# A change to a kernel

A Trainium2 kernel in raw Bass. Each change is traced through the code before it is run; then its result is given, and at the end why.

## The inputs

The reference program's inputs, by name, type and shape:

~~~text
x: float32 [6250, 256]
src: int32 [100000]
dst: int32 [100000]
edge_weight: float32 [100000]
L0_gnn_W: float32 [256, 256]
L0_gnn_b: float32 [256]
L0_mix_Wq: float32 [256, 256]
L0_mix_Wkv: float32 [512, 256]
L0_mix_Wproj: float32 [256, 256]
L0_mix_bproj: float32 [256]
L0_ffn_router_w: float32 [32, 256]
L0_ffn_router_b: float32 [32]
L0_ffn_W1: float32 [32, 256, 64]
L0_ffn_b1: float32 [32, 64]
L0_ffn_W2: float32 [32, 64, 256]
L0_ffn_b2: float32 [32, 256]
L1_gnn_W: float32 [256, 256]
L1_gnn_a_l: float32 [1, 4, 64]
L1_gnn_a_r: float32 [1, 4, 64]
L1_mix_kln_weight: float32 [8, 1, 32]
L1_mix_kln_bias: float32 [8, 1, 32]
L1_mix_vln_weight: float32 [8, 1, 32]
L1_mix_vln_bias: float32 [8, 1, 32]
L1_ffn_gate_w: float32 [256, 16]
L1_ffn_gate_b: float32 [16]
L1_ffn_w1: float32 [16, 256, 512]
L1_ffn_b1: float32 [16, 512]
L1_ffn_w2: float32 [16, 512, 256]
L1_ffn_b2: float32 [16, 256]
L1_ffn_gamma: float32 [256]
L1_ffn_beta: float32 [256]
~~~

## The kernel

This version passes the check below. Parts that the changes do not touch are left out, as marked.

~~~python
from contextlib import ExitStack, contextmanager
import concourse.bass as bass
from concourse import mybir
F32 = mybir.dt.float32
I32 = mybir.dt.int32
U32 = mybir.dt.uint32
BF16 = mybir.dt.bfloat16
F16 = mybir.dt.float16
ALU = mybir.AluOpType
ACT = mybir.ActivationFunctionType
AX_X = mybir.AxisListType.X
RMAX = bass.bass_isa.ReduceOp.max
ds = bass.ds
P = 128
NODES, D, EDGES = 6250, 256, 100000
# ... lines 16 to 36 left out
SPAN = 16
# ... lines 38 to 74 left out
        self.engine, self.sem, self.n, self.i, self.per = engine, sem, 0, None, 0
# ... lines 76 to 80 left out
    def then(self, ins):
        self.add(ins)
        self.settle()
# ... lines 84 to 91 left out
def gps_two_layers(nc, x, src, dst, edge_weight, L0_gnn_W, L0_gnn_b, L0_mix_Wq, L0_mix_Wkv, L0_mix_Wproj,
# ... lines 93 to 96 left out
    with ExitStack() as ctx:
# ... lines 98 to 119 left out
        xres = take(T * D)
        ident, tri, ones, iota = take(P), take(P), take(P), take(P)
        zeros, no_edges = take(P), take(2 * SPAN)
# ... lines 123 to 145 left out
        ps = ctx.enter_context(nc.psum_tensor("ps", [P, 8 * 512], F32))
        def bank(b, width=512, at=0):
            return ps[:, b * 512 + at:b * 512 + at + width]
        def half(b, i, width=D):
            return ps[:, b * 512 + i * 256:b * 512 + i * 256 + width]
        V, G = Steps(nc.vector, sem("dve_step")), Steps(nc.gpsimd, sem("pool_step"))
# ... lines 152 to 166 left out
        def rank_step(dve, b, step, pos, temps):
            key_t, eq, scan, part = temps
            if step == 0:
                V_SORT.then(dve.tensor_scalar(eq, key_t, iota[:, ds(b, 1)], None, ALU.is_equal))
# ... lines 171 to 272 left out
        def slot_experts(dve, E, m, slot_e):
            counts, place, n = m["counts"], m["place"], slot_e.shape[1]
            tiles, of = [P, min(n, P), E], place[:, 0:n]
            for s0 in range(0, n, T):
                s1 = min(s0 + T, n)
                grid = counts[:, 0:(s1 - s0) * E].rearrange("p (s e) -> p s e", e=E)
                V.then(dve.tensor_tensor(grid, iota[:, s0:s1].unsqueeze(2).to_broadcast([P, s1 - s0, E]),
# ... lines 280 to 495 left out
        with nc.Block() as block:
# ... lines 497 to 540 left out
            def _(pool):
                G.add(pool.memset(ident, 0.0))
                G.add(pool.memset(tri, 1.0))
                pool.iota(iota_i, [[1, P]], base=0, channel_multiplier=0).then_inc(kc, 1)
                pool.iota(lane_i, [[0, 1]], base=0, channel_multiplier=1).then_inc(kc, 1)
# ... lines 546 to 550 left out
                pool.iota(vv["vid_i"], [[P, VT]], base=0, channel_multiplier=1).then_inc(vis_back, 1)
# ... lines 552 to 568 left out
            def _(act):
# ... lines 570 to 581 left out
                for c in range(LOOPS):
                    act.wait_ge(tp_done, c + 2)
                    act.copy(group7(xres, c), psA).then_inc(xt_done, 2)
# ... lines 585 to 654 left out
            def _(dve):
# ... lines 656 to 660 left out
                dve.memset(zeros, 0.0).then_inc(z_in, 1)
# ... lines 662 to 672 left out
                V.add(dve.tensor_copy(iota, iota_i))
# ... lines 674 to 676 left out
                V.add(dve.tensor_scalar(edge_hi, iota[:, 0:BUCKETS], float(P), P - 0.5, ALU.mult, ALU.add))
# ... lines 678 to 764 left out
                def weighted_hot(g, u):
                    n = g * U + u
                    dve.tensor_scalar(hot_w[:, g % 2, u, :], iota, v_loc[:, n:n + 1], v_w[:, n:n + 1],
# ... lines 768 to 810 left out
                def rank_src(b, step):
                    V.settle()
                    if step == 0:
                        V.add(dve.tensor_scalar(eq_s, key_s, iota[:, b:b + 1], None, ALU.is_equal))
# ... lines 815 to 821 left out
                def sort_keys(step):
# ... lines 823 to 845 left out
                    else:
                        V.add(dve.tensor_copy(iota_n, iota[:, 0:SLOTS_S]))
                        V.then(dve.tensor_copy(iota_c, iota.unsqueeze(2).to_broadcast([P, P, GS])))
# ... lines 849 to 863 left out
                def side_work(g, u):
# ... lines 865 to 916 left out
                    if 0 <= i < T and u == 2:
                        dve.wait_ge(mix_ps, i + 1)
                        dve.wait_ge(x_back, (i + 1) * 16)
                        dve.tensor_tensor(tile_of(xres, i), x_ring[i % 3], bank(7, D), ALU.add).then_inc(mix_add, 1)
# ... lines 921 to 929 left out
            def _(pe):
# ... lines 931 to 954 left out
                def project(c):
# ... lines 956 to 958 left out
                    for i in LATE:
                        if i == 0 and c + 1 < LOOPS:
                            pe.wait_ge(xt_done, c * 2 + 4)
                        for k in range(KD):
                            at = (c * B + i) * D + k * P
                            last = pe.matmul(half(0, B + i), xres[:, at:at + P], w0[:, k * D:(k + 1) * D],
# ... lines 965 to 978 left out
                pe.matmul(psC, zeros, v_ring[:, 0, :, :].rearrange("p k n -> p (k n)"), start=True, stop=False,
                          skip_group_check=True)
                pe.wait_ge(edges_ready, 1)
                def keys_values(i):
                    if i >= 2:
                        pe.wait_ge(kv_read, i - 1)
                    for k in range(KD):
                        last = pe.matmul(bank(4 + i % 2), tile_of(xres, i)[:, k * P:(k + 1) * P],
# ... lines 987 to 994 left out
                def queries(i):
                    if i:
                        pe.wait_ge(q_read, i)
                    for o in range(KD):
                        for k in range(KD):
                            last = pe.matmul(bank(4, P, o * P), wqT[:, k * D + o * P:k * D + (o + 1) * P],
                                             tile_of(xres, i)[:, k * P:(k + 1) * P], start=(k == 0), stop=(k == KD - 1))
# ... lines 1002 to 1169 left out
        def mask_padding(dve):
            last = xres[:, (T - 1) * D:]
# ... lines 1172 to 1176 left out
        def moments_of(dve, c):
            for i in group_tiles(c):
                V.add(dve.bn_stats(stats[:, i * 6:(i + 1) * 6], xres[:, i * D:(i + 1) * D]))
# ... lines 1180 to 1203 left out
        def edge_blocks(dve, step):
# ... lines 1205 to 1220 left out
            elif step == 1:
# ... lines 1222 to 1228 left out
                V.then(dve.tensor_scalar(part_at, iota[:, 0:PARTS_S], float(BLK_COLS * P), float(TABLE), ALU.mult,
                                         ALU.add))
                V.then(dve.tensor_tensor(hop3[:, :, T - 1], part_at, to3[:, :, T - 1], ALU.subtract))
                V.then(dve.tensor_scalar(block_id, iota[:, 0:BLK_COLS], float(P), lane, ALU.mult, ALU.add))
# ... lines 1233 to 1260 left out
        with nc.Block() as block:
# ... lines 1262 to 1289 left out
            def _(act):
# ... lines 1291 to 1298 left out
                for c in range(LOOPS):
# ... lines 1300 to 1302 left out
                    for i in group_tiles(c):
                        last = act.activation(xn_tile(i), xres[:, i * D:(i + 1) * D], ACT.Identity, bias=nmr[:, i:i + 1],
# ... lines 1305 to 1317 left out
            def _(dve):
                def layer0_sum(c):
                    got = acc3[:, c * B:(c + 1) * B, 0:D]
                    a = xres[:, c * B * D:(c + 1) * B * D].rearrange("p (i d) -> p i d", d=D)
# ... lines 1322 to 1358 left out
                V.add(dve.tensor_scalar(rev, iota[:, 0:E0], -1.0, float(E0), ALU.mult, ALU.add))
# ... lines 1360 to 1372 left out
                V.add(dve.tensor_copy(iota_s, iota))
# ... lines 1374 to 1379 left out
                V.then(dve.tensor_copy(iota_l, iota.unsqueeze(2).to_broadcast([P, P, SC0])))
# ... lines 1381 to 1553 left out
        with nc.Block() as block:
# ... lines 1555 to 1564 left out
            def _(pool):
                pool.iota(vv["vid_i"], [[P, VT]], base=0, channel_multiplier=1).then_inc(vis_back, 1)
# ... lines 1567 to 1590 left out
            def _(act):
                def normalise_part(c, k, parts):
# ... lines 1593 to 1598 left out
                    for i in tiles:
                        last = act.activation(xn7[c % 2][:, (i - c * B) * D:(i - c * B + 1) * D],
                                              xres[:, i * D:(i + 1) * D], ACT.Identity, bias=nmr_l[:, i:i + 1],
# ... lines 1602 to 1645 left out
            def _(dve):
                def layer0_out(c):
                    dve.wait_ge(gather_done[3 + c % 2], GD_B[3 + c % 2] + (c // 2 + 1) * B * 16)
                    a = xres[:, c * B * D:(c + 1) * B * D]
# ... lines 1650 to 1718 left out
                for k in range(KD):
                    m, at = kvm[:, k * P:(k + 1) * P], slice(k * P, (k + 1) * P)
                    t = kv_t[:, at]
                    V.add(dve.scalar_tensor_tensor(m, psC[:, k * (P + 1):k * (P + 1) + P], wk_c[:, k:k + 1],
                                                   wv_b[:, at], ALU.mult, ALU.mult))
                    V.then(dve.tensor_tensor(t, bank(6, P, k * P), wv_b[:, at], ALU.mult))
                    V.then(dve.scalar_tensor_tensor(m, bv_b[:, at], kcol[:, k:k + 1], m, ALU.mult, ALU.add))
                    V.then(dve.scalar_tensor_tensor(m, t, bk_c[:, k:k + 1], m, ALU.mult, ALU.add))
                    V.then(dve.scalar_tensor_tensor(m, bv_b[:, at], kcol[:, KD + k:KD + k + 1], m, ALU.mult, ALU.add))
                    V.then(dve.scalar_tensor_tensor(m, m, 1.0 / NODES, blk, ALU.mult, ALU.mult))
                    last = dve.tensor_tensor(m, m, ident, ALU.add)
                last.then_inc(kvm_done, 1)
            @block.tensor
            def _(pe):
                def flip(u):
                    pe.wait_ge(xn_done, 2 * LOOPS + unit_tiles(u)[-1] // B + 1)
                    if u >= 2:
                        pe.wait_ge(xt_done, XT_L + u - 1)
                    for n, i in enumerate(unit_tiles(u)):
                        c = i // B
                        for k in range(KD):
                            at = (i - c * B) * D + k * P
                            last = pe.transpose(bank(u % 2, P, n * D + k * P), xn7[c % 2][:, at:at + P], ident)
                    last.then_inc(tp_done, 1)
                def project(i):
                    if i >= 3:
                        pe.wait_ge(h_sb, LOOPS + i - 2)
                    for k in range(KD):
                        last = pe.matmul(bank(2 + i % 3, ROW1), xt_tile(i)[:, k * P:(k + 1) * P],
                                         g1_w[:, k * ROW1:(k + 1) * ROW1], start=(k == 0), stop=(k == KD - 1))
                    last.then_inc(h_ps, 1)
                def gram_sums(c):
                    pe.wait_ge(z_done, c + 2)
                    for i in range(B):
                        for k in range(KD):
                            last = pe.matmul(psC[:, k * (P + 1):(k + 1) * (P + 1)], z7v[:, i, k, 0:P], z7v[:, i, k, :],
                                             start=False, stop=False, skip_group_check=True)
                    last.then_inc(gram, 1)
                def visit_flips(js):
                    cols = vv["cols"].rearrange("p (v f e) -> p v f e", v=VT, f=2)
                    for j in js:
                        pe.wait_ge(vis_cols, (VT + j + 1) * 2)
                        for f in range(2):
                            last = pe.transpose(visit_bank(j)[:, f * P:(f + 1) * P], cols[:, j, f, :], ident)
                        last.then_inc(vis_ps, 1)
                pe.wait_ge(z_done, 1)
                pe.matmul(psC, zeros, z7[:, 0:KD * (P + 1)], start=True, stop=False, skip_group_check=True)
                pe.sem_inc(gram, 1)
                flip(0)
                for c in range(LOOPS):
                    for u in range(SLOT_AT[c], SLOT_AT[c + 1]):
                        if u + 1 < UNITS:
                            flip(u + 1)
                        pe.wait_ge(xt_done, XT_L + u + 1)
                        for i in unit_tiles(u):
                            project(i)
                    if c:
                        gram_sums(c - 1)
                gram_sums(LOOPS - 1)
                visit_flips(range(4))
                pe.wait_ge(vis_kept, VT + 1)
                visit_flips(range(4, VT))
                pe.wait_ge(s_done, 1)
                for k in range(KD):
                    last = pe.matmul(bank(6, P, k * P), s_bc[:, k * P:(k + 1) * P], ident, start=True, stop=True)
                last.then_inc(s_ps, 1)
        SLOT_W = U * ROW1
        rows = [arena[:, at:at + SLOT_W].rearrange("p (u w) -> p u w", u=U)
                for at in (arena_words - KD * P - SLOT_W, *(XNT + n * SLOT_W for n in range(R - 1)))]
        assert XNT + (R - 1) * SLOT_W <= ACC
        scratch(ACC + BUCKETS * ACC_W)
        hot_b = [take(U * P // 2).bitcast(BF16) for _ in range(2)]
        hot_t = take(U * P // 2).bitcast(BF16)
        ident_b = take(P // 2).bitcast(BF16)
        lc = take(BUCKETS * 2 * GH)
        lc_parts = take(BUCKETS * PARTS * 2 * GH // 2).bitcast(BF16)
        look = take(U * 2 * GH).rearrange("p (u w) -> p u w", u=U)
        r_max, r_rows = take(GH), take(GH * P)
        score = take(U * GH).rearrange("p (u h) -> p u h", u=U)
        assert place["at"] <= FREE
# ... lines 1799 to 1805 stand in the diff
        rows_done = gather_done[0:R]
        ROWS_BEFORE = GD_C[0:R]
        SUMS_BEFORE, ADDS_BEFORE = NVIS + 2 * U, NVIS + GNN0_BANKS
        lcp = lc_parts.rearrange("p (t q w) -> p t q w", q=PARTS, w=2 * GH)
        LW = PARTS * 2 * GH
        ZERO_W = 100
        assert BUCKETS * ACC_W % ZERO_W == 0
        (rm_done, rm_ps, lc_done, hots_done, hott_ps, hott_done, look_ps, score_done, ex_done, msg_done,
         hot_done32, den_in) = (
            sem(n) for n in ("rm_done rm_ps lc_done hots_done hott_ps hott_done look_ps score_done ex_done "
                             "msg_done hot_done32 den_in").split())
        with nc.Block() as block:
            @block.gpsimd
            def _(pool):
                for n in range(NVIS1):
                    r, u = n // U % R, n % U
                    if n % HALF_U == 0:
                        if n >= R * U:
                            pool.wait_ge(gnn_ps, n + (SUMS_BEFORE + HALF_U))
                        elif n % U == 0 and r:
                            pool.wait_ge(mx_ps, -(-r * SLOT_W // (B * D)))
                        pool.sem_inc(dma_turn, 1)
                    gather_row(pool, rows[r][:, u, :], ROW1, v_idx[:, n:n + 1], h1_table, rows_done[r])
            @block.scalar
            def _(act):
                def keep_hot(g):
                    act.wait_ge(hott_ps, g + 1)
                    act.copy(hot_t, bank(0, U * P // 2).bitcast(BF16)).then_inc(hott_done, 1)
                def widen_hot(g, b):
                    act.wait_ge(hots_done, g + 1)
                    act.copy(hot[:, b, :, :].rearrange("p u n -> p (u n)"), hot_b[b]).then_inc(hot_done32, 1)
                def weigh(g, r):
                    act.wait_ge(score_done, g + 1)
                    act.activation(ex_ps, score, ACT.Exp, scale=-1.0).then_inc(ex_done, 1)
                    act.activation(rows[r][:, :, D:D + GH], score, ACT.Exp, scale=-1.0).then_inc(den_in, 1)
                act.copy(acc.rearrange("p (a b) -> p a b", b=ZERO_W), zeros[:, 0:ZERO_W].unsqueeze(1).to_broadcast(
                    [P, BUCKETS * ACC_W // ZERO_W, ZERO_W])).then_inc(edges_ready, 1)
                for g in range(2):
                    keep_hot(g)
                    widen_hot(g, g)
                weigh(0, 0)
                for g in range(GROUPS1):
                    if g + 1 < GROUPS1:
                        weigh(g + 1, (g + 1) % R)
                    if g + 2 < GROUPS1:
                        keep_hot(g + 2)
                        act.wait_ge(gnn_ps, g * U + (SUMS_BEFORE + (R + 1) * U))
                        widen_hot(g + 2, g % 2)
            @block.vector
            def _(dve):
                V.then(dve.tensor_reduce(r_max, rl3[:, 0:T, 0:GH].rearrange("p t h -> p h t"), AX_X, ALU.max))
                dve.tensor_copy(r_rows.rearrange("p (h n) -> p h n", h=GH),
                                r_max.unsqueeze(2).to_broadcast([P, GH, P])).then_inc(rm_done, 1)
                dve.wait_ge(rm_ps, 1)
                V.then(dve.tensor_reduce(r_max, bank(7, GH * P).rearrange("p (h n) -> p h n", h=GH), AX_X, ALU.max))
                dve.sem_inc(rm_done, 1)
                V.then(dve.memset(lc, 0.0))
                V.add(dve.tensor_copy(lc3[:, 0:T, 0:GH], rl3[:, 0:T, GH:]))
                bound = lc3[:, 0:T, GH:]
                V.then(dve.tensor_tensor(bound, rl3[:, 0:T, GH:], r_max.unsqueeze(1).to_broadcast([P, T, GH]), ALU.add))
                V.then(dve.scalar_tensor_tensor(bound, bound, ALPHA, bound, ALU.mult, ALU.max))
                V.then(dve.tensor_scalar(bound, bound, -LIFT - OTHER, None, ALU.add))
                for q in range(PARTS):
                    V.then(dve.tensor_copy(lcp[:, :, q, :], lc3))
                    if q + 1 < PARTS:
                        V.then(dve.tensor_tensor(lc3, lc3, lcp[:, :, q, :], ALU.subtract))
                V.then(dve.tensor_copy(ident_b, ident))
                dve.sem_inc(lc_done, 1)
                dve.sem_inc(gnn_add, GNN1_BANKS)
                def one_hot(g, b, lanes):
                    wide = [P, U, P]
                    dve.tensor_tensor(hot_b[b].rearrange("p (u n) -> p u n", u=U), lanes.unsqueeze(1).to_broadcast(wide),
                                      v_loc[:, ds(g * U, U)].unsqueeze(2).to_broadcast(wide), ALU.is_equal
                                      ).then_inc(hots_done, 1)
                def attend(g, stage):
                    r, b = g % R, g % 2
                    if stage == 0:
                        dve.wait_ge(rows_done[r], g // R * (16 * U) + (ROWS_BEFORE[r] + 16 * U))
                        dve.wait_ge(look_ps, g + 1)
                        V.add(dve.tensor_reduce(look, bank(2 + b, U * LW).rearrange(
                            "p (u q w) -> p u w q", u=U, q=PARTS), AX_X, ALU.add))
                    elif stage == 1:
                        V.settle()
                        V.add(dve.tensor_tensor(score, look[:, :, 0:GH], rows[r][:, :, D:D + GH], ALU.add))
                    elif stage == 2:
                        V.settle()
                        V.add(dve.scalar_tensor_tensor(score, score, ALPHA, score, ALU.mult, ALU.max))
                    elif stage == 3:
                        V.settle()
                        dve.scalar_tensor_tensor(score, look[:, :, GH:], OTHER, score, ALU.add, ALU.subtract
                                                 ).then_inc(score_done, 1)
# ... lines 1897 to 1903 stand in the diff
                        msg = rows[r][:, q:q + HALF_U, 0:D].rearrange("p u (h f) -> p u h f", h=GH)
                        ex = ex_ps[:, q:q + HALF_U, :].unsqueeze(3).to_broadcast([P, HALF_U, GH, GF])
                        dve.tensor_tensor(msg, msg, ex, ALU.mult).then_inc(msg_done, 1)
                STAGES = 7
                for g in range(2):
                    one_hot(g, g, iota)
                for c in range(LOOPS):
                    dve.wait_ge(mx_ps, c + 1)
# ... lines 1912 to 1918 stand in the diff
                for g in range(GROUPS1):
                    tiles = load_tiles(dve, g * U)
                    for u in range(U):
                        add_sums(dve, g * U + u, tiles[u], ACC_W, 4 + (g * U + u) % GNN1_BANKS, SUMS_BEFORE + R * U,
                                 ADDS_BEFORE + GNN1_BANKS)
                        if u >= U - STAGES and g + 1 < GROUPS1:
                            attend(g + 1, u - (U - STAGES))
                dve.wait_ge(gnn_add, NVIS + NVIS1 + GNN0_BANKS + GNN1_BANKS)
            @block.tensor
            def _(pe):
                pe.wait_ge(rm_done, 1)
                for h in range(GH):
                    last = pe.transpose(bank(7, P, h * P), r_rows[:, h * P:(h + 1) * P], ident)
                last.then_inc(rm_ps, 1)
                for c in range(LOOPS):
                    if c == 1:
                        pe.wait_ge(rm_done, 2)
                    if c >= 2:
                        pe.wait_ge(mx_add, c - 1)
                    for n, i in enumerate(group_tiles(c)):
                        for k in range(KD):
                            last = pe.matmul(half(4 * (c % 2), n)[:, k * P:(k + 1) * P],
                                             xt_tile(i)[:, k * P:(k + 1) * P], kvm[:, k * P:(k + 1) * P],
                                             start=True, stop=True)
                    last.then_inc(mx_ps, 1)
                pe.wait_ge(lc_done, 1)
                pe.wait_ge(mx_add, LOOPS)
                pe.sem_inc(gnn_ps, R * U)
                def flip_hot(g, b):
                    pe.wait_ge(hots_done, g + 1)
                    for u in range(U):
                        last = pe.transpose(bank(0, P // 2, u * P // 2).bitcast(BF16), hot_b[b][:, u * P:(u + 1) * P],
                                            ident_b)
                    last.then_inc(hott_ps, 1)
                def look_up(g, b):
                    tiles = load_tiles(pe, g * U)
                    pe.wait_ge(hott_done, g + 1)
                    for u in range(U):
                        last = pe.matmul(bank(2 + b, LW, u * LW), hot_t[:, u * P:(u + 1) * P],
                                         lc_parts[:, ds(tiles[u] * LW, LW)], start=True, stop=True)
                    last.then_inc(look_ps, 1)
                flip_hot(0, 0)
                look_up(0, 0)
                flip_hot(1, 1)
                for g in range(GROUPS1):
                    r, b = g % R, g % 2
                    if g + 1 < GROUPS1:
                        look_up(g + 1, 1 - b)
                    pe.wait_ge(hot_done32, g + 1)
                    pe.wait_ge(den_in, g + 1)
                    for u in range(U):
                        if u % HALF_U == 0:
                            pe.wait_ge(msg_done, g * 2 + (u // HALF_U + 1))
                        if u == HALF_U and g + 2 < GROUPS1:
                            flip_hot(g + 2, b)
# ... lines 1974 to 1979 stand in the diff
        MIX = E1 + 1
        ACC_END = ACC + BUCKETS * ACC_W
        EARLY_W1 = (ACC - W1_AT) // W_E
        EARLY_W2 = (ACC_END + 2 * B * D - W2_AT) // W_E
        scratch(GRAPH, W1_AT)
        top_w = take(K1 * T)
        x_from = take(SLOT_TILES + K1).bitcast(I32)
        y_to = take(SLOT_TILES).bitcast(I32)
        slot_e = take(SLOT_TILES + K1).bitcast(I32)
        b1_t = take(E1 * FB)
        RINGS = place["at"]
        x_in, x_t = [take(D) for _ in range(4)], [take(D) for _ in range(2)]
        w1_ring = [take(W_E) for _ in range(2)]
        h_t = [take(F1) for _ in range(2)]
        y_ring = [take(D) for _ in range(3)]
        beta_b = take(D)
        scratch(RINGS, W1_AT)
        gates, eq, mix_w = take(T * E1), take(T * E1), take(T * MIX)
        picks = take(K1 * T * E1 // 2).bitcast(BF16)
        gw, gate_b, b1_raw, rev = take(KD * E1), take(E1), take(P), take(E1)
        top_v, first = take(K1 * T), take(T)
        pos_i, lane_i, tile_i = (take(K1 * T).bitcast(I32) for _ in range(3))
        lane_f, tile_f = (take(K1 * T // 2).bitcast(F16) for _ in range(2))
        scratch(ACC_END)
        xt2 = [take(B * D) for _ in range(2)]
        memory = choice_memory(K1, E1)
        den7, nmr = take(B * GH), take(T)
        scratch(RINGS, W1_AT)
        SC = 7
        SORT1, SORT_BEFORE = K1 * T // SC, SORT_GROUPS + SORT0
        assert SORT1 * SC == K1 * T
        hot_l = [take(P * SC // 2).bitcast(F16).rearrange("p (n c) -> p n c", c=SC) for _ in range(2)]
        hot_s = [take(SLOT_TILES * SC // 2).bitcast(F16).rearrange("p (c n) -> p c n", c=SC) for _ in range(2)]
        hot_c = [take(SLOT_TILES * SC).bitcast(F16).rearrange("p (c k n) -> p c k n", c=SC, k=2) for _ in range(2)]
        assert place["at"] <= RINGS + 2 * T * E1 + K1 * T * E1 + T * MIX
        scratch(ACC_END + 2 * B * D + K1 * T * E1, ACC_END + 2 * B * D + 2 * K1 * T * E1)
        t7 = arena[:, place["at"]:place["at"] + B * D]
        iota_l = take(P * SC // 2).bitcast(F16).rearrange("p (n c) -> p n c", c=SC)
        iota_s = take(P // 2).bitcast(F16)
        s_code, s_to, s_dump = take(2 * SLOT_TILES), take(SLOT_TILES), take(SLOT_TILES)
        scratch(W1_AT)
        w1_all, w2_all = take(E1 * W_E), take(E1 * W_E)
        xt2v = [a.rearrange("p (i k n) -> p i k n", i=B, k=KD) for a in xt2]
        picks4 = picks.rearrange("p (k t e) -> p k t e", k=K1, e=E1)
        mix3 = mix_w.rearrange("p (t e) -> p t e", e=MIX)
        ld_m2 = block_in[LOOPS - 1]
        b1_ps, tw_in, tw_exp, pick_ps, pick_done, rows_scaled, rows_added = (
            sem(n) for n in "b1_ps tw_in tw_exp pick_ps pick_done rows_scaled rows_added".split())
        CALL3, TP, XT = 3 * LOOPS, 1 + 2 * LOOPS + UNITS, 3 * LOOPS + UNITS
        (in_ps, in_done, m1h_ps, h_done, w1_done, m2h_ps, y_done) = (
            sem(n) for n in "in_ps in_done m1h_ps h_done w1_done m2h_ps y_done".split())
        x_got, y_put = gather_done[0:4], gather_done[4:7]
        AHEAD = 4
        def x_there(s):
            return GD_L[s % AHEAD] + 16 * (s // AHEAD + 1)
        def y_there(s):
            return GD_L[4 + s % 3] + 16 * (s // 3 + 1)
        def fetch1(pool, s):
            pool.indirect_dma_start(x_in[s % AHEAD], None, xn_table,
                                    bass.IndirectOffsetOnAxis(ap=x_from[:, s:s + 1], axis=0)
                                    ).then_inc(x_got[s % AHEAD], 16)
        with nc.Block() as block:
            @block.gpsimd
            def _(pool):
                for c in range(LOOPS):
                    a = xres[:, c * B * D:(c + 1) * B * D].rearrange("p (i d) -> p i d", d=D)
                    pool.wait_ge(rows_scaled, c + 1)
                    pool.tensor_tensor(a, a, acc3[:, c * B:(c + 1) * B, 0:D], ALU.add).then_inc(rows_added, 1)
                pool.wait_ge(pos_done, 3)
                pool.wait_ge(xn_out, (2 * LOOPS + 1) * 16)
                pool.sem_inc(dma_turn, 1)
                for s in range(AHEAD):
                    fetch1(pool, s)
            @block.sync
            def _(sp):
                sp.dma_start(gw.rearrange("p (k e) -> p k e", k=KD),
                             L1_ffn_gate_w.rearrange("(k p) e -> p k e", p=P)).then_inc(ld_m, 16)
                sp.dma_start(gate_b, L1_ffn_gate_b.partition_broadcast(P)).then_inc(ld_m, 16)
                sp.dma_start(b1_raw[0:E1 * FB, :], L1_ffn_b1.rearrange("e (f p) -> (e f) p", p=P)).then_inc(ld_m, 16)
                def load_w1(e):
# ... lines 2060 to 2085 left out
            def _(act):
# ... lines 2087 to 2098 left out
                for c in range(LOOPS):
# ... lines 2100 to 2102 left out
                    for i in group_tiles(c):
                        last = act.activation(xn_tile(i), xres[:, i * D:(i + 1) * D], ACT.Identity, bias=nmr[:, i:i + 1],
# ... lines 2105 to 2118 left out
            def _(dve):
# ... lines 2120 to 2129 left out
                def moments(c):
                    dve.wait_ge(rows_added, c + 1)
                    for i in group_tiles(c):
                        V.add(dve.bn_stats(stats[:, i * 6:(i + 1) * 6], xres[:, i * D:(i + 1) * D]))
# ... lines 2134 to 2187 left out
                V.then(dve.tensor_scalar(rev, iota[:, 0:E1], -1.0, float(E1), ALU.mult, ALU.add))
# ... lines 2189 to 2212 left out
                V.add(dve.tensor_copy(iota_l, iota.unsqueeze(2).to_broadcast([P, P, SC])))
                V.add(dve.tensor_copy(iota_s, iota))
# ... lines 2215 to 2232 left out
                V.then(dve.tensor_scalar(s_dump, iota[:, 0:SLOT_TILES], float(P), lane, ALU.mult, ALU.add))
# ... lines 2234 to 2289 left out
        with nc.Block() as block:
# ... lines 2291 to 2318 left out
            def _(dve):
# ... lines 2320 to 2329 left out
                for s in range(SLOT_TILES):
# ... lines 2331 to 2336 left out
                    if s % B == 3 and s // B < LOOPS:
                        c = s // B
                        a = xres[:, c * B * D:(c + 1) * B * D].rearrange("p (i d) -> p i d", d=D)
# ... lines 2340 to 2397 left out
        with nc.Block() as block:
            @block.sync
            def _(sp):
# ... lines 2401 to 2415 left out
                def store(c):
                    sp.wait_ge(out_done, c + 1)
                    tiles = B if c < LOOPS - 1 else B - 1
                    sp.dma_start(out[c * B * P:(c * B + tiles) * P, :].rearrange("(i p) d -> p i d", p=P),
                                 xres[:, c * B * D:(c * B + tiles) * D].rearrange("p (i d) -> p i d", d=D)
# ... lines 2421 to 2427 left out
                sp.dma_start(out[(T - 1) * P:, :], xres[0:TAIL, (T - 1) * D:]).then_inc(out_st, 16)
                sp.wait_ge(out_st, (LOOPS + 1) * 16)
            @block.scalar
            def _(act):
# ... lines 2432 to 2436 left out
                def plain(c):
# ... lines 2438 to 2440 left out
                    for n, i in enumerate(group_tiles(c)):
                        last = act.activation(half(4, n), xres[:, i * D:(i + 1) * D], ACT.Identity,
# ... lines 2443 to 2462 left out
            def _(dve):
# ... lines 2464 to 2503 left out
                def finish(c):
# ... lines 2505 to 2507 left out
                    a = xres[:, c * B * D:(c + 1) * B * D]
# ... lines 2509 to 2519 left out
            def _(pe):
# ... lines 2521 to 2526 left out
                for b in range(4, 8):
                    pe.matmul(bank(b), zeros, xres[:, 0:512], start=True, stop=True).then_inc(banks_done, 1)
# ... lines 2529 to 2559 left out
~~~

## The check

Each version is built for the chip and then run in the instruction-level simulator with its race detector on. The run must end, and the outputs must be finite and agree with the reference within bounds. A version can fail by a data race, a semaphore race, a deadlock, NaN or inf, wrong values, a read of memory that it has not written, or a refusal by the build. The simulator fills memory that was never written with NaN and refuses most reads of bytes that still belong to an earlier tile.

## Change 1, to the kernel above

~~~diff
--- before.py
+++ after.py
@@ -1799,7 +1799,6 @@
         scratch(FREE)
         hot = take(2 * U * P).rearrange("p (b u n) -> p b u n", b=2, u=U)
         assert place["at"] <= arena_words - KD * P - SLOT_W
-        lanes_ps = bank(7, P)
         ex_ps = bank(1, U * GH).rearrange("p (u h) -> p u h", u=U)
         lc3 = lc.rearrange("p (t w) -> p t w", w=2 * GH)
         rl3 = rl_all.rearrange("p (t w) -> p t w", w=2 * GH)
@@ -1897,7 +1896,7 @@
                     elif stage == 4:
                         if g + 2 < GROUPS1:
                             dve.wait_ge(hot_done32, g + 1)
-                            one_hot(g + 2, b, lanes_ps)
+                            one_hot(g + 2, b, iota)
                     else:
                         dve.wait_ge(ex_done, g + 1)
                         q = (stage - 5) * HALF_U
@@ -1912,7 +1911,6 @@
                     a = xres[:, c * B * D:(c + 1) * B * D]
                     dve.tensor_tensor(a, a, half(4 * (c % 2), 0, B * D), ALU.add).then_inc(mx_add, 1)
                 dve.wait_ge(mx_add, LOOPS)
-                V.then(dve.tensor_copy(lanes_ps, iota))
                 dve.wait_ge(edges_ready, 2)
                 for stage in range(STAGES):
                     attend(0, stage)
@@ -1974,6 +1972,7 @@
                         pe.wait_ge(gnn_add, g * U + (ADDS_BEFORE + u + 1))
                         pe.matmul(bank(4 + (g * U + u) % GNN1_BANKS, ACC_W), hot[:, b, u, :], rows[r][:, u, 0:ACC_W],
                                   start=True, stop=True).then_inc(gnn_ps, 1)
+                        pe.matmul(bank(7, D), zeros, xres[:, 0:D], start=True, stop=True)
         W_E = KD * F1
         assert W_E == FB * D
         W1_AT, W2_AT = arena_words - 2 * E1 * W_E, arena_words - E1 * W_E
~~~

### Trace

1. The diff by hunk.
 - Hunk 1 drops the name `lanes_ps = bank(7, P)`.
 - Hunk 2 makes stage 4 of `attend` call `one_hot(g + 2, b, iota)`.
 - Hunk 3 removes `V.then(dve.tensor_copy(lanes_ps, iota))`, a DVE write of bank 7 with its settle.
 - Hunk 4 adds, after each sum matmul, a PE matmul of `zeros` by `xres[:, 0:D]` into `bank(7, D)`, with no increment.

2. Name `lanes_ps`. Its printed uses were the definition, the copy and stage 4, and all three are gone or replaced. No other printed line uses it.

3. Operand `iota` in `one_hot`. Is it legal, with the same values? `lanes_ps` was a copy of `iota`: fp32, [P, 128]. The printed trips `one_hot(g, g, iota)` for g = 0 and 1 already form `iota.unsqueeze(1).to_broadcast([P, U, P])`. Now g + 2 = 2, 3 and so on use the same form. `iota` is written in the first block by `V.add(dve.tensor_copy(iota, iota_i))` and is used again two blocks later by `tensor_scalar(rev, iota[:, 0:E1], ...)`, so it is meant to stay alive. Nothing printed in this block writes it. Both SBUF inputs span all 128 partitions, so they start in one quadrant, and the Trainium skill's cross-quadrant hang for VectorE does not arise. Contention with GpSimd on the shared port costs only time.

4. The removed copy on DVE. Which wait went with it? Only the settle on its own step count. The preceding `dve.wait_ge(mx_add, LOOPS)` and following `dve.wait_ge(edges_ready, 2)` remain. Stage 0's `V.add(dve.tensor_reduce(look, ...))` reads banks 2 or 3 after `look_ps`, and stage 1 begins with `V.settle()`. No consumer of V counts outside DVE is printed here. The guard on rewriting `hot_b[b]`, `hot_done32 >= g + 1`, is unchanged.

5. The new matmul's operands. `zeros` is P = 128 columns of fp32, set in the first block by `dve.memset(zeros, 0.0)`, and already serves as a stationary operand in `pe.matmul(psC, zeros, ...)`. `xres[:, 0:D]` is 256 fp32 columns. The output is 256 fp32 columns, 1024 bytes, half of one 2 KiB bank. Sizes and types are legal.

6. Is the `xres` read ordered after its writes? DVE rewrites group c = 0, covering columns 0 to B*D, with `.then_inc(mx_add, 1)`. PE passes `pe.wait_ge(mx_add, LOOPS)` before its `sem_inc(gnn_ps, R * U)` and before the g loop. So the first added matmul, g = 0 and u = 0, reads finished bytes. No printed instruction writes `xres` later in this block.

7. Bank 7 inside this block. The earlier users are PE transposes of `r_rows`, read by DVE before `rm_done` reaches 2, and the `half(4 * (c % 2), 0, B * D)` reads on odd c, which can reach bank 7. PE waits for `rm_done >= 2` at c = 1, and `mx_add >= LOOPS` covers every odd read. After that, DVE's only later bank 7 accesses were the copy and reads of `lanes_ps`, now removed together. Other printed uses: `hott` bank 0, `ex_ps` bank 1, `look_up` banks 2 and 3, sums in 4 + n % GNN1_BANKS.

8. Could the sums also land in bank 7? GNN1_BANKS is not printed. In the passing version a sum there would have overwritten the lanes DVE compares with in every later group, giving wrong one-hots, so the rotation stays within 4 to 6. The added start=True clears bits of bank 7 only, and the neighbouring sums each use start=True in their own banks. No open group is disturbed.

9. Semaphores. The added instruction increments nothing. `gnn_ps` still rises once per visit, so the pool, ACT and `add_sums` waits keep their values. No wait is added, so no cycle appears.

10. The last trip. DVE's final `dve.wait_ge(gnn_add, ...)` covers the sum matmul, not the dummy after it. The next block adds into `xres` on pool and may use bank 7. Does the block's end wait for PE? `kvm` gives a hint: its final write increments `kvm_done`, yet PE in this block reads `kvm` with no printed wait on it. That fits a block exit that finishes each engine, though the left-out lines of the earlier block could hold such a wait. This stays the only open point, and no printed line shows a fault.

11. The forecast is a pass. The matmul result is never read, so values cannot change. The riskiest new access is the dummy matmul's write of bank 7 and read of `xres`; `pe.wait_ge(mx_add, LOOPS)` closes it within the block. The residual risk is a race at the block's end.

Verdict before the run: it passes the check (chance of passing: 80 in 100).

### Result

The version passed the check. It also gave the right result on a Trainium2 chip.

## Why change 1 passed

A near version failed with a data race:

~~~text
PsumBankConflict: PSUM bank conflict (core 0): PE WRITE(ps) and the earlier DVE READ(ps) both use PSUM bank 1, partitions 0-31, and nothing orders them: the earlier instruction is DVE instruction #3423 and engine PE is only synchronized with DVE instructions through #3422.
Prior Instruction I-36205 : DVE TensorTensor wait:S[ex_done]>=1 out=[dt.float32@arena_set+51888:[[53200, 128], [264, 4], [1, 256]]] in=[dt.float32@arena_set+51888:[[53200, 128], [264, 4], [1, 256]], dt.float32@ps_set+528:[[4096, 128], [1, 16], [0, 64]]] op=AluOpType.mult  update:S[msg_done]++1
[cut]
~~~

From that version to this one:

~~~diff
--- before.py
+++ after.py
@@ -1800,5 +1800,4 @@
         hot = take(2 * U * P).rearrange("p (b u n) -> p b u n", b=2, u=U)
         assert place["at"] <= arena_words - KD * P - SLOT_W
-        lanes_ps = bank(7, P)
         ex_ps = bank(1, U * GH).rearrange("p (u h) -> p u h", u=U)
         lc3 = lc.rearrange("p (t w) -> p t w", w=2 * GH)
@@ -1810,5 +1809,4 @@
         LW = PARTS * 2 * GH
         ZERO_W = 100
-        IDLE_SUMS = 1
         assert BUCKETS * ACC_W % ZERO_W == 0
         (rm_done, rm_ps, lc_done, hots_done, hott_ps, hott_done, look_ps, score_done, ex_done, msg_done,
@@ -1899,5 +1897,5 @@
                         if g + 2 < GROUPS1:
                             dve.wait_ge(hot_done32, g + 1)
-                            one_hot(g + 2, b, lanes_ps)
+                            one_hot(g + 2, b, iota)
                     else:
                         dve.wait_ge(ex_done, g + 1)
@@ -1914,5 +1912,4 @@
                     dve.tensor_tensor(a, a, half(4 * (c % 2), 0, B * D), ALU.add).then_inc(mx_add, 1)
                 dve.wait_ge(mx_add, LOOPS)
-                V.then(dve.tensor_copy(lanes_ps, iota))
                 dve.wait_ge(edges_ready, 2)
                 for stage in range(STAGES):
@@ -1976,6 +1973,5 @@
                         pe.matmul(bank(4 + (g * U + u) % GNN1_BANKS, ACC_W), hot[:, b, u, :], rows[r][:, u, 0:ACC_W],
                                   start=True, stop=True).then_inc(gnn_ps, 1)
-                        for _ in range(IDLE_SUMS):
-                            pe.matmul(bank(1, D, D), zeros, xres[:, 0:D], start=True, stop=True)
+                        pe.matmul(bank(7, D), zeros, xres[:, 0:D], start=True, stop=True)
         W_E = KD * F1
         assert W_E == FB * D
~~~

The place most likely to break is the bank the added matmul writes. `pe.matmul(bank(7, D), zeros, xres[:, 0:D], ...)` carries no wait, so bank 7 must have no unordered DVE or ACT access. In this version it has none printed. `lanes_ps = bank(7, P)`, its copy and its stage 4 reads are gone, and `one_hot(g + 2, b, iota)` reads SBUF. The earlier DVE reads of bank 7, by the reduce into `r_max` and by the odd-c `half(...)` adds, are ordered by `rm_done` and by PE's `pe.wait_ge(mx_add, LOOPS)`, which also covers the `xres` operand.

The near version wrote `bank(1, D, D)`, columns 256 to 511 of bank 1. `ex_ps = bank(1, U * GH)` lies in that bank, and DVE multiplies by it at stages 5 and 6. The message names that pair: a PE write and DVE TensorTensor #3423 reading `ps_set+528`, 16 columns into bank 1, with PE synchronized only through #3422. Disjoint columns do not help. The PSUM page's rule, which the message applies, is that two engines must be ordered per bank and quadrant, not per address. Moving the target to bank 7 removes that shared bank; dropping `lanes_ps` keeps bank 7 from becoming another. No run of a version with bank 7 written and `lanes_ps` kept is shown.

The trace in hindsight. Step 7 decided it: after `mx_add` reaches LOOPS no printed DVE or ACT instruction of this block touches bank 7. Step 6 closes the other operand. Step 8 rested on an inference, since GNN1_BANKS is not printed; the inference is sound, as a sum in bank 7 would overwrite `lanes_ps` in the passing kernel. Step 10 left the block's end open, and its hint from `kvm` does not hold: PE's `pe.wait_ge(rm_done, 1)` is met by a DVE instruction that comes after the last `kvm` write, and the message counts such a wait as covering the earlier DVE instructions. The pass shows no conflict there in the simulator, and the chip run gave the right result. Step 3 rested partly on left-out lines for `iota`'s lifetime, which the result settles for this kernel. Step 3 also miscounts the blocks: as printed, `tensor_scalar(rev, iota[:, 0:E1], ...)` stands in the block right after the changed one, four after the first, not two; its conclusion that `iota` stays alive is unaffected.

To carry over. When an unsynchronized PE write is added to a PSUM bank, list every DVE and ACT access to that whole bank that could overlap it, disjoint columns included, and find the wait that orders each or the edit that removes it.
